# A change to a kernel

A Trainium2 kernel in Tile for eight cores. Each change is traced through the code before it is run; then its result is given, and at the end why.

## The inputs

From the reference program:

~~~python
kernel_name = 'mk_macaron_d1_jaxref_r8_a7a9cc'
~~~

The reference program's inputs, by name, type and shape, before any split over the cores:

~~~text
L0_attn_x: bfloat16 [8, 512, 128]
L0_attn_w_qkv: bfloat16 [192, 128]
L0_attn_w_proj: bfloat16 [128, 128]
L0_attn_q_gain: bfloat16 [16]
L0_ffn_router_w: bfloat16 [8, 128]
L0_ffn_rg: bfloat16 [8, 128, 512]
L0_ffn_ru: bfloat16 [8, 128, 512]
L0_ffn_rd: bfloat16 [8, 512, 128]
L0_ffn_sg: bfloat16 [128, 1024]
L0_ffn_su: bfloat16 [128, 1024]
L0_ffn_sd: bfloat16 [1024, 128]
~~~

## The kernel

This version passes the check below. Parts that the changes do not touch are left out, as marked.

~~~python
import numpy as np
import ml_dtypes
import concourse.bass as bass
from concourse import mybir
AF = mybir.ActivationFunctionType
ALU = mybir.AluOpType
AX = mybir.AxisListType
BF = mybir.dt.bfloat16
F16 = mybir.dt.float16
F32 = mybir.dt.float32
I32 = mybir.dt.int32
EPS = float(np.finfo(np.float32).eps)
GRP = [list(range(8))]
W = 64
CAP = 640.0
OFF = 1000.0
ASC = 1.0 / 64
GMAX = 21.0
def input_shard_spec():
    return {"L0_attn_x": (("core_a", "core_b", "hbm"), None, None)}
def bc(ap, axis, n):
    u = ap.unsqueeze(axis)
    shape = list(u.shape)
    shape[axis] = n
    return u.to_broadcast(shape)
def kernel(tc, ins, outs):
    nc = tc.nc
    V, A, G, T, S = nc.vector, nc.scalar, nc.gpsimd, nc.tensor, nc.sync
# ... lines 29 to 32 left out
    c16 = np.concatenate([np.eye(128), ut, np.ones((128, 128)), np.tile(np.arange(W)[None] - OFF, (128, 1)), ut - 1.0,
                          np.tile(np.arange(128)[None], (128, 1)), tok, np.tile(128.0 * np.arange(6)[None], (128, 1)),
                          np.tile((np.arange(16) > 0)[None], (128, 1))], 1).astype(np.float16)
# ... lines 36 to 39 left out
    tie = np.tile((-1e-30 * np.arange(8))[None], (128, 1))
# ... lines 41 to 43 left out
    c32 = np.concatenate([np.eye(128), cs, tie, selh, np.tile(640.0 * np.arange(8)[None], (128, 1))], 1).astype(np.float32)
# ... lines 45 to 48 left out
    with tc.sbuf_pool(name="w", bufs=1) as wp, tc.sbuf_pool(name="a", bufs=1) as ap, tc.sbuf_pool(name="s", bufs=2) as sp:
      if True:
        x0 = wp.tile([128, 4, 128], BF, name="x0")
        vpid = V.partition_id()
        dum = wp.tile([128, 1], F32, name="dum")
# ... lines 54 to 57 left out
        k16 = wp.tile([128, NC16], F16, name="k16")
        A.dma_start(out=k16[:, 0:384], in_=c16_d[:, 0:384])
        A.dma_start(out=k16[:, 384:NC16], in_=c16_d[:, 384:NC16])
        rw = wp.tile([8, 128], BF, name="rw")
        S.dma_start(out=rw[:], in_=ins["L0_ffn_router_w"][:, :])
        k32 = wp.tile([128, 212], F32, name="k32")
        A.dma_start(out=k32[:], in_=c32_d[:, :])
        tw = wp.tile([64, 5, 128], BF, name="tw")
        S.dma_start(out=tw[:, 0:3, :], in_=ins["L0_attn_w_qkv"].rearrange("(k p) h -> p k h", p=64))
        S.dma_start(out=tw[:, 3:5, :], in_=ins["L0_attn_w_proj"].rearrange("(k p) h -> p k h", p=64))
        sg = wp.tile([128, 1024], BF, name="sg")
        su = wp.tile([128, 1024], BF, name="su")
        sd = wp.tile([128, 8, 128], BF, name="sd")
# ... lines 71 to 73 left out
        gain_b = wp.tile([128, 16], BF, name="gain_b")
        S.dma_start(out=gain_b[:], in_=ins["L0_attn_q_gain"][:].unsqueeze(0).to_broadcast([128, 16]))
        pid = S.partition_id()
        rmask = wp.tile([128, 16], F32, name="rmask")
        S.dma_start(out=rmask[:], in_=tri_d[bass.ds(pid, 1), :].to_broadcast([128, 16]))
        eg = wp.tile([128, 1, 512], BF, name="eg")
        eu = wp.tile([128, 1, 512], BF, name="eu")
        ed = wp.tile([128, 4, 128], BF, name="ed")
# ... lines 82 to 84 left out
        rg = wp.tile([128, 8, 512], BF, name="rg")
        ru = wp.tile([128, 8, 512], BF, name="ru")
        rd = wp.tile([128, 8, 4, 128], BF, name="rd")
        def load_experts():
            for e in range(8):
                S.dma_start(out=rg[:, e], in_=ins["L0_ffn_rg"][e])
                S.dma_start(out=ru[:, e], in_=ins["L0_ffn_ru"][e])
                S.dma_start(out=rd[:, e], in_=ins["L0_ffn_rd"][e].rearrange("(p c) h -> p c h", c=4))
# ... lines 93 to 97 left out
        thr, rst = k16[:, o + 320:o + 326], k16[:, o + 326:o + 342]
        id16, u16, one16, iot = k16[:, 0:128], k16[:, 128:256], k16[:, 256:384], k16[:, 384:384 + W]
        QX = [ap.tile([128, 4, 128], F16, name="Q%d" % i) for i in range(2)]
        KS = [ap.tile([128, 4, 128], F16, name="K%d" % i) for i in range(2)]
# ... lines 102 to 105 left out
        va = ap.tile([128, 4, 4, 9], F16, name="va")
        G.memset(va[:], 1.0)
        rwT = wp.tile([128, 8], F32, name="rwT")
        rwb = wp.tile([128, 8], BF, name="rwb")
        rsum = wp.tile([128, 8], F32, name="rsum")
        idb = wp.tile([128, 128], BF, name="idb")
        V.tensor_copy(idb[:], id16)
        oneb = wp.tile([128, 128], BF, name="oneb")
        V.tensor_copy(oneb[:], one16)
        with tc.psum_pool(name="pp0", bufs=1) as pp0:
            pr = pp0.tile([128, 8], BF, name="pr", tag="m")
# ... lines 117 to 119 left out
            ps = pp0.tile([128, 8], F32, name="ps", tag="m2")
            T.matmul(ps[:], lhsT=oneb[:], rhs=rwb[:], start=True, stop=True)
            V.tensor_copy(rsum[:], ps[:])
        def rsqrt(v, n, iters, nm):
            *_, y = rsqrt_steps(v, n, iters, nm)
            return y
        def rsqrt_steps(v, n, iters, nm):
            y = sp.tile([128, n], F32, name="ry" + nm, tag="ry%d" % n)
            t = sp.tile([128, n], F32, name="rt" + nm, tag="rt%d" % n)
            u = sp.tile([128, n], F32, name="ru" + nm, tag="ru%d" % n)
# ... lines 130 to 142 left out
        def stats(x, nm, iters=3):
            st = sp.tile([128, 4, 6], F32, name="st" + nm, tag="st")
            mv = sp.tile([128, 4, 2], F32, name="mv" + nm, tag="mv")
            for j in range(4):
                V.bn_stats(st[:, j, :], x[:, j, :])
                V.bn_aggr(mv[:, j, :], st[:, j, :])
            vv = sp.tile([128, 8], F32, name="vv" + nm, tag="vv")
            V.tensor_scalar(vv[:, 0:4], mv[:, :, 1], 1e-5, None, ALU.add)
            V.tensor_scalar(vv[:, 4:8], mv[:, :, 1], 1.0 + EPS, EPS * 1e-5, ALU.mult, ALU.add)
            return mv, rsqrt(vv[:], 8, iters, nm)
        def centre(x, mv, nm):
            xc = sp.tile([128, 4, 128], F32, name="xc" + nm, tag="xc")
            for j in range(4):
                V.tensor_scalar(xc[:, j, :], x[:, j, :], mv[:, j, 0:1], None, ALU.subtract)
            return xc
        def ffn(x, y, nm, hi, mid=None):
            with tc.psum_pool(name="pg" + nm, bufs=2) as pg, tc.psum_pool(name="pu" + nm, bufs=2) as pu, \
                    tc.psum_pool(name="pacc" + nm, bufs=1) as pacc, tc.psum_pool(name="pm" + nm, bufs=3) as pm:
                ffn_body(x, y, nm, hi, pg, pu, pacc, pm, mid)
        def ffn_body(x, y, nm, hi, pg, pu, pacc, pm, mid):
            AD = BF if hi else F16
            asc = 1.0 if hi else ASC
            nt = 2 if hi else 1
            def small(n, shape, dt=F32):
                return sp.tile(shape, dt, name=n + nm, tag=n, bufs=1)
            mv, rs = stats(x, nm)
            xc = centre(x, mv, nm)
            xcT = sp.tile([128, 512], F32, name="xcT" + nm, tag="xcT", bufs=1)
            pt = pm.tile([128, 512], F32, name="pt" + nm, tag="m")
# ... lines 172 to 174 left out
            pl = pm.tile([128, 4, 8], F32, name="pl" + nm, tag="m")
            for j in range(4):
                T.matmul(pl[:, j, :], lhsT=xcT[:, 128 * j:128 * j + 128], rhs=rwT[:], start=True, stop=True)
            L = small("L", [128, 4, 8])
            V.tensor_tensor(L[:], pl[:], bc(tieb, 1, 4), ALU.add)
            hs = [sp.tile([128, 4, 128], F16, name="h%d" % k + nm, tag="h%d" % k, bufs=1) for k in range(nt)]
            if hi:
                h32 = sp.tile([128, 4, 128], F32, name="h32" + nm, tag="h32", bufs=1)
# ... lines 183 to 188 left out
            for k in range(nt):
                ph = pm.tile([128, 512], F16, name="ph%d" % k + nm, tag="m")
                for j in range(4):
                    T.transpose(ph[:, 128 * j:128 * j + 128], hs[k][:, j, :], id16)
                hTk = sp.tile([128, 512], F16, name="hT%d" % k + nm, tag="hT%d" % k, bufs=1)
                A.copy(hTk[:], ph[:])
# ... lines 195 to 202 left out
            V.tensor_reduce(m2[:], L2[:], axis=AX.X, op=ALU.max)
            mk = small("mk", [128, 4, 8], F16)
            V.tensor_tensor(mk[:], L[:], bc(m2[:], 2, 8), ALU.is_ge)
            pk = pm.tile([128, 96], F32, name="pk" + nm, tag="m")
            T.matmul(pk[:, 0:32], lhsT=one16, rhs=mk[:].rearrange("p j e -> p (j e)"), start=True, stop=True)
            T.matmul(pk[:, 32:64], lhsT=u16, rhs=mk[:].rearrange("p j e -> p (j e)"), start=True, stop=True)
            full = pk[:, 64:96].rearrange("p (a b e) -> p a b e", a=2, b=2)
            mk4 = mk[:].rearrange("p (a b) e -> p a b e", b=2)
            for b in range(2):
                T.matmul(full, lhsT=u16, rhs=bc(mk4[:, :, b, :], 2, 2), start=(b == 0), stop=False, skip_group_check=True)
            T.matmul(full[:, :, 1, :], lhsT=id16, rhs=mk4[:, :, 0, :], start=False, stop=False, skip_group_check=True)
            for b in range(2):
                T.matmul(full[:, 1, :, :], lhsT=one16, rhs=bc(mk4[:, 0, b, :], 1, 2), start=False, stop=(b == 1), skip_group_check=True)
            cnt = small("cnt", [128, 8])
            V.tensor_reduce(cnt[:], pk[:, 0:32].rearrange("p (j e) -> p e j", e=8), axis=AX.X, op=ALU.add)
            call = sp.tile([128, 8, 8], F32, name="call" + nm, tag="call" + nm, bufs=1)
# ... lines 219 to 222 left out
            rk = small("rk", [128, 4, 8], F16)
            V.scalar_tensor_tensor(rk[:].rearrange("p j e -> p (j e)"), mk[:].rearrange("p j e -> p (j e)"), -OFF, pk[:, 32:64], ALU.mult, ALU.add)
            flag = small("flag", [128, 1])
            V.tensor_reduce(flag[:], pk[:, 0:32], axis=AX.X, op=ALU.max)
# ... lines 227 to 230 left out
            acc = pacc.tile([128, 4, 128], F32, name="acc" + nm, tag="acc")
            uid = [0]
            def hidden(act, gT, N, wg, wu, cw):
                uid[0] += 1
                pgt = pg.tile([128, 512], F32, name="g%d" % uid[0] + nm, tag="g")
                put = pu.tile([128, 512], F32, name="u%d" % uid[0] + nm, tag="u")
# ... lines 237 to 240 left out
                sl = sp.tile([128, 512], F32 if hi else F16, name="sl%d" % uid[0] + nm, tag="sl")
                A.activation(sl[:], pgt[:], AF.Silu)
                if hi:
                    a32 = sp.tile([128, 512], F32, name="a32%d" % uid[0] + nm, tag="a32", bufs=3)
                    V.tensor_tensor(a32[:], put[:], sl[:], ALU.mult)
                    A.copy(act[0], a32[:])
                    (G if uid[0] % 2 else V).tensor_tensor(act[1], a32[:], act[0], ALU.subtract)
                else:
                    V.scalar_tensor_tensor(act[0], put[:], asc, sl[:], ALU.mult, ALU.mult)
            sgv, suv = (w[:].rearrange("p (m c) -> p c m", c=8) for w in (sg, su))
            acts = [sp.tile([128, 8, 512], AD, name="acts%d" % k + nm, tag="acts%d" % k, bufs=1) for k in range(nt)]
# ... lines 252 to 260 left out
            wd = small("wd", [128, 4, 8])
            V.tensor_tensor(wd[:], mk[:], bc(w2[:], 2, 8), ALU.mult)
            eqt = small("eqt", [128, 4, 8])
            V.tensor_tensor(eqt[:], eq[:], bc(th[:], 2, 8), ALU.mult)
# ... lines 265 to 274 left out
            for c in range(8):
                for j in range(4):
                    for k in range(nt):
                        T.matmul(acc[:, j, :], lhsT=acts[k][:, c, 128 * j:128 * j + 128], rhs=sd[:, c, :], start=(c == 0 and j == 0 and k == 0), stop=False, skip_group_check=True)
            def routed(ps, acc, first):
                n2 = nm + "p%d" % ps
                it = iot
                if ps:
                    it_t = sp.tile([128, W], F16, name="it" + n2, tag="it")
                    V.tensor_scalar(it_t[:], iot, float(W * ps), None, ALU.add)
                    it = it_t[:]
                hg = [sp.tile([128, 8, 4, W], F16, name="hg%d" % k + n2, tag="hg%d" % k, bufs=1) for k in range(nt)]
                ST = sp.tile([128, 4, 4, 128], F16, name="ST" + n2, tag="ST", bufs=1)
                ohs = []
                for j in range(4):
                    oh = sp.tile([128, 8, W], F16, name="oh" + n2, tag="oh%d" % j, bufs=1)
# ... lines 291 to 293 left out
                    for k in range(nt):
                        pd = pm.tile([128, 8, W], F32, name="pd" + n2, tag="m")
                        T.matmul(pd[:].rearrange("p e c -> p (e c)"), lhsT=hs[k][:, j, :], rhs=ohf, start=True, stop=True)
                        A.copy(hg[k][:, :, j, :], pd[:])
                for j in range(4):
                    pw = pm.tile([128, 4, 128], F16, name="pw" + n2, tag="m")
                    for q in range(4):
                        T.transpose(pw[:, q, :], ohs[j][:, 128 * q:128 * q + 128], id16)
                    A.copy(ST[:, j], pw[:])
                pws = pm.tile([128, 4, 4, 4], F32, name="pws" + n2, tag="m")
# ... lines 304 to 310 left out
                for q in range(4):
                    acs = []
                    for e in (2 * q, 2 * q + 1):
                        ac = [sp.tile([128, 4, 4 * W], AD, name="ac%d" % k + n2, tag="ac%d" % k, bufs=3) for k in range(nt)]
# ... lines 315 to 320 left out
                    pe = pm.tile([128, 4, 128], F32, name="pe" + n2, tag="m")
                    for j in range(4):
                        for c in range(4):
                            for k in range(nt):
                                for eo in range(2):
                                    T.matmul(pe[64 * eo:64 * eo + 64, j, :], lhsT=acs[eo][k][:, c, W * j:W * j + W], rhs=rd[:, 2 * q + eo, c, :], start=(j == 0 and c == 0 and k == 0), stop=(c == 3 and k == nt - 1), skip_group_check=True)
                    ev = [sp.tile([128, 4, 128], AD, name="eo%d" % k + n2, tag="eo%d" % k) for k in range(nt)]
                    if hi:
                        e32 = sp.tile([128, 4, 128], F32, name="e32" + n2, tag="e32")
# ... lines 330 to 334 left out
                    for j in range(4):
                        for k in range(nt):
                            T.matmul(acc[:, j, :], lhsT=ST[:, j, q, :], rhs=ev[k][:, j, :], start=(first and q == 0 and j == 0 and k == 0), stop=(q == 3 and k == nt - 1), skip_group_check=True)
            if mid:
                mid(pm)
            routed(0, acc, False)
            V.scalar_tensor_tensor(y[:], acc[:], 0.5 / asc, x[:], ALU.mult, ALU.add)
            fl = nc.values_load(flagi[0:1, 0:1], min_val=0, max_val=128)
            with tc.If(fl > W):
                acc2 = pacc.tile([128, 4, 128], F32, name="acc2" + nm, tag="acc")
                routed(1, acc2, True)
                V.scalar_tensor_tensor(y[:], acc2[:], 0.5 / asc, y[:], ALU.mult, ALU.add)
        i128r = wp.tile([128, 128, 8], F16, name="i128r")
        msk = wp.tile([128, 2, 128], BF, name="msk")
        w3 = tw[:].rearrange("p k (g c) -> p (k g) c", c=64)
        tab = ap.tile([64, 10, 64], F32, name="t_ab")
        tsc = ap.tile([64, 10], BF, name="t_sc")
        thp = ap.tile([64, 10], F32, name="t_thp")
        thn = ap.tile([64, 10], F32, name="t_thn")
        q1 = ap.tile([64, 10, 64], BF, name="t_q1")
        q2 = ap.tile([64, 10, 64], BF, name="t_q2")
        def tern_a():
            A.activation(tab[:], w3, AF.Abs)
        def tern_b():
            sm = ap.tile([64, 10], F32, name="t_sm")
            V.tensor_reduce(sm[:], tab[:], axis=AX.X, op=ALU.add)
            V.tensor_scalar(tsc[:], sm[:], 1.0 / 64, None, ALU.mult)
            V.tensor_scalar(tsc[:], tsc[:], float(np.float32(ml_dtypes.bfloat16(1e-8))), None, ALU.max)
            V.tensor_scalar(thp[:], tsc[:], 0.501953125, None, ALU.mult)
            V.tensor_scalar(thn[:], tsc[:], -0.501953125, None, ALU.mult)
        def tern_c():
            V.tensor_tensor(q1[:], w3, bc(thp[:], 2, 64), ALU.is_gt)
            V.tensor_tensor(q2[:], w3, bc(thn[:], 2, 64), ALU.is_lt)
        def tern_d():
            G.tensor_tensor(q1[:], q1[:], q2[:], ALU.subtract)
            G.tensor_tensor(q1[:], q1[:], bc(tsc[:], 2, 64), ALU.mult)
            G.tensor_tensor(q1[:], q1[:], w3, ALU.subtract)
            G.tensor_tensor(q1[:], q1[:], w3, ALU.add)
        def tern_e(pm):
            pt = pm.tile([128, 320], BF, name="t_pt", tag="m")
            q1v = q1[:].rearrange("p (k g) c -> p k (g c)", g=2)
            for k in range(5):
                T.transpose(pt[:, 64 * k:64 * k + 64], q1v[:, k, :], idb[0:64, 0:64])
            wT = wp.tile([128, 320], BF, name="wT")
            A.copy(wT[:], pt[:])
            return wT
        hd = nc.dram_tensor("hd", [8, 128, 1024], F16)
        ed_d = nc.dram_tensor("ed_d", [8, 5, 128, 128], F32)
        def gather(out, table, idx):
            G.indirect_dma_start(out=out, out_offset=None, in_=table, in_offset=bass.IndirectOffsetOnAxis(ap=idx, axis=0))
        def ffn_ep(x, y):
            with tc.psum_pool(name="epg", bufs=2) as pg, tc.psum_pool(name="epu", bufs=2) as pu, \
                    tc.psum_pool(name="epacc", bufs=1) as pacc, tc.psum_pool(name="epm", bufs=3) as pm:
                ET = mybir.EngineType
                with tc.manual_schedule(engines={ET.PE, ET.Activation, ET.DVE, ET.Pool}):
                    ffn_ep_body(x, y, pg, pu, pacc, pm)
        def ffn_ep_body(x, y, pg, pu, pacc, pm):
            nm = "E"
            def small(n, shape, dt=F32):
                return sp.tile(shape, dt, name=n + nm, tag=n + nm, bufs=1)
            xT = sp.tile([128, 512], BF, name="xT" + nm, tag="xT", bufs=1)
            pt = pm.tile([128, 512], BF, name="pt" + nm, tag="m")
            for j in range(4):
                T.transpose(pt[:, 128 * j:128 * j + 128], x[:, j, :], idb[:])
            A.copy(xT[:], pt[:])
            tern_a()
            pl = pm.tile([128, 4, 8], F32, name="pl" + nm, tag="m")
            for j in range(4):
                T.matmul(pl[:, j, :], lhsT=xT[:, 128 * j:128 * j + 128], rhs=rwb[:], start=True, stop=True)
            st = small("st", [128, 4, 6])
            mv = small("mv", [128, 4, 2])
            for j in range(4):
                V.bn_stats(st[:, j, :], x[:, j, :])
            for j in range(4):
                V.bn_aggr(mv[:, j, :], st[:, j, :])
            vv = small("vv", [128, 8])
            V.tensor_scalar(vv[:, 0:4], mv[:, :, 1], 1e-5, None, ALU.add)
            V.tensor_scalar(vv[:, 4:8], mv[:, :, 1], 1.0 + EPS, EPS * 1e-5, ALU.mult, ALU.add)
            ms = small("ms", [128, 4, 8])
            V.tensor_tensor(ms[:], bc(mv[:, :, 0], 2, 8), bc(rsum[:], 1, 4), ALU.mult)
            steps = rsqrt_steps(vv[:], 8, 3, nm)
            next(steps)
            V.tensor_tensor(ms[:], bc(tieb, 1, 4), ms[:], ALU.subtract)
            next(steps)
            L = small("L", [128, 4, 8])
            V.tensor_tensor(L[:], pl[:], ms[:], ALU.add)
            next(steps)
            m1 = small("m1", [128, 4])
            V.tensor_reduce(m1[:], L[:], axis=AX.X, op=ALU.max)
            next(steps)
            eq = small("eq", [128, 4, 8])
            V.tensor_tensor(eq[:], L[:], bc(m1[:], 2, 8), ALU.is_equal)
            next(steps)
            L2 = small("L2", [128, 4, 8])
            V.scalar_tensor_tensor(L2[:], eq[:], -1e30, L[:], ALU.mult, ALU.add)
            next(steps)
            m2 = small("m2", [128, 4])
            V.tensor_reduce(m2[:], L2[:], axis=AX.X, op=ALU.max)
            next(steps)
            mk = small("mk", [128, 4, 8], F16)
            V.tensor_tensor(mk[:], L[:], bc(m2[:], 2, 8), ALU.is_ge)
            *_, rs = steps
            mall = small("mall", [128, 8, 32], F16)
            hx = small("hx", [128, 4, 2, 128], F16)
            with tc.collective(replica_groups=GRP, shared_outs=[mall[:], hd[:, :, :]], sems=2) as cc:
                rm, rh = cc.sems
                inc = cc.remote_dma_broadcast_einops(mall[:], mk[:].rearrange("p j e -> p (j e)"), remote_sem=rm, repeat="R p f -> S p R f")
                h32 = small("h32", [128, 4, 128])
                for j in range(4):
                    V.tensor_scalar(h32[:, j, :], x[:, j, :], mv[:, j, 0:1], rs[:, j:j + 1], ALU.subtract, ALU.mult)
                A.copy(hx[:, :, 0, :], h32[:])
                V.tensor_tensor(hx[:, :, 1, :], h32[:], hx[:, :, 0, :], ALU.subtract)
                inc2 = cc.remote_dma_broadcast_einops(hd[:, :, :], hx[:].rearrange("p j k c -> p (j k c)"), remote_sem=rh, repeat="R p f -> S R p f")
                V.tensor_copy(i128r[:], bc(i128, 2, 8))
                cc.wait_inc(rm, inc, acquire=[mall[:]])
                cc.wait_inc(rh, inc2, acquire=[hd[:, :, :]])
            hT = []
            for k in range(2):
                ph = pm.tile([128, 512], F16, name="ph%d" % k + nm, tag="m")
                for j in range(4):
                    T.transpose(ph[:, 128 * j:128 * j + 128], hx[:, j, k, :], id16)
                hTk = sp.tile([128, 512], F16, name="hT%d" % k + nm, tag="hT%d" % k, bufs=1)
                A.copy(hTk[:], ph[:])
                hT.append(hTk)
            def gate_up(i, gT, N, wg, wu, cw):
                pgt = pg.tile([128, 512], F32, name="g" + i + nm, tag="g")
                put = pu.tile([128, 512], F32, name="u" + i + nm, tag="u")
                for dst, w in ((pgt, wg), (put, wu)):
                    for c in range(cw):
                        for k in range(2):
                            T.matmul(dst[:, N * c:N * c + N], lhsT=w(c), rhs=gT[k], start=(k == 0), stop=(k == 1))
                return pgt, put
            def product(i, gu, act, eng):
                sl = sp.tile([128, 512], F32, name="sl" + i + nm, tag="sl")
                A.activation(sl[:], gu[0][:], AF.Silu)
                a32 = sp.tile([128, 512], F32, name="a32" + i + nm, tag="a32", bufs=3)
                V.tensor_tensor(a32[:], gu[1][:], sl[:], ALU.mult)
                def split():
                    A.copy(act[0], a32[:])
                    eng.tensor_tensor(act[1], a32[:], act[0], ALU.subtract)
                return split
            sgv, suv = (w[:].rearrange("p (m c) -> p c m", c=8) for w in (sg, su))
            acts = [sp.tile([128, 8, 512], BF, name="acts%d" % k + nm, tag="acts%d" % k, bufs=1) for k in range(2)]
            def shared_gu(c):
                return gate_up("s%d" % c, [h[:] for h in hT], 512, lambda _: sgv[:, c, :], lambda _: suv[:, c, :], 1)
            def shared_prod(c, gu, eng):
                return product("s%d" % c, gu, [acts[k][:, c, :] for k in range(2)], eng)
            me = small("me", [128, 16, 2], F16)
            V.tensor_copy(me[:].rearrange("p t b -> p (t b)").unsqueeze(2), mall[:].rearrange("p r (j e) -> p (r j) e", e=8)[:, :, bass.ds(vpid, 1)])
            M2 = small("M2", [128, 16], F16)
            V.tensor_tensor(M2[:], me[:, :, 0], me[:, :, 1], ALU.add)
            Ci = small("Ci", [128, 16], F16)
            V.tensor_tensor_scan(Ci[:], one16[:, 0:16], M2[:], 0.0, ALU.mult, ALU.add)
            mt = small("mt", [128, 32, 2], F16)
            V.tensor_tensor(mt[:], tokc, bc(me[:].rearrange("p t b -> p (t b)"), 2, 2), ALU.mult)
            pr = pm.tile([128, 16, 2], F32, name="pr" + nm, tag="m")
            T.matmul(pr[:], lhsT=um1, rhs=bc(M2[:], 2, 2), start=True, stop=False, skip_group_check=True)
            T.matmul(pr[:, :, 1], lhsT=id16, rhs=me[:, :, 0], start=False, stop=False, skip_group_check=True)
            T.matmul(pr[:], lhsT=one16, rhs=bc(Ci[:], 2, 2), start=False, stop=True, skip_group_check=True)
            gu = shared_gu(0)
            gu1 = shared_gu(1)
            rk = small("rk", [128, 32], F16)
            V.tensor_copy(rk[:], pr[:].rearrange("p t b -> p (t b)"))
            ge = small("ge", [128, 32, 6], F16)
            V.tensor_tensor(ge[:], bc(rk[:], 2, 6), bc(thr, 1, 32), ALU.is_ge)
            hs_ = small("hs_", [128, 32], F16)
            with nc.allow_low_precision("small integers"):
                V.tensor_reduce(hs_[:], ge[:, :, 1:6], axis=AX.X, op=ALU.add)
            lo = small("lo", [128, 32], F16)
            V.scalar_tensor_tensor(lo[:], hs_[:], -128.0, rk[:], ALU.mult, ALU.add)
            shared_prod(0, gu, G)()
            Bs = [sp.tile([128, 128, 8], F16, name="B%d" % q + nm, tag="B%d" % q, bufs=1) for q in range(4)]
            def onehot(q):
                V.tensor_tensor(Bs[q][:], i128r[:], bc(lo[:, 8 * q:8 * q + 8], 1, 128), ALU.is_equal)
            onehot(0)
            gd = small("gd", [128, 32, 5], F16)
            V.tensor_tensor(gd[:], ge[:, :, 0:5], ge[:, :, 1:6], ALU.subtract)
            AV = small("AV", [128, 32, 2, 5], F16)
            V.tensor_tensor(AV[:], bc(gd[:], 2, 2), bc(mt[:], 3, 5), ALU.mult)
            pi = pm.tile([128, 2, 5], F32, name="pi" + nm, tag="m")
            for q in range(4):
                if q:
                    onehot(q)
                for t in range(8):
                    T.matmul(pi[:].rearrange("p c h -> p (c h)"), lhsT=Bs[q][:, :, t], rhs=AV[:, 8 * q + t].rearrange("p c h -> p (c h)"), start=(q == 0 and t == 0), stop=(q == 3 and t == 7), skip_group_check=True)
            acc = pacc.tile([128, 4, 128], F32, name="acc" + nm, tag="acc")
            def warm(n):
                for _ in range(n):
                    T.matmul(acc[:].rearrange("p j h -> p (j h)"), lhsT=id16, rhs=hT[0][:], start=True, stop=True, skip_group_check=True)
            gu2 = shared_gu(2)
            warm(5)
            idx = small("idx", [128, 5], I32)
            pis = small("pis", [128, 2, 5])
            V.tensor_copy(pis[:], pi[:])
            V.scalar_tensor_tensor(idx[:], pis[:, 1, :], 512.0, pis[:, 0, :], ALU.mult, ALU.add)
            V.tensor_copy(rg[:, 0, 0:2], idx[:, 0:2])
            load_experts()
            gx = [sp.tile([128, 256], F16, name="gx%d" % t, tag="gx%d" % t, bufs=1) for t in range(5)]
            for t in range(5):
                gather(gx[t][:], hd.rearrange("r p (j c) -> (r p j) c", c=256), idx[:, t:t + 1])
            split1 = shared_prod(1, gu1, V)
            split2 = shared_prod(2, gu2, V)
            split1()
            split2()
            tern_b()
            for i in range(2):
                V.tensor_tensor(msk[:, i, :], u16, id16, ALU.add)
            mr = small("mr", [128, 8, 32], F16)
            V.tensor_tensor(mr[:], mall[:], bc(rmask[:, 0:8], 2, 32), ALU.mult)
            mb = small("mb", [128, 8], F16)
            with nc.allow_low_precision("small integers"):
                V.tensor_reduce(mb[:], mr[:].rearrange("p r (j e) -> p e (r j)", e=8), axis=AX.X, op=ALU.add)
            pf = pm.tile([128, 4, 8], F32, name="pf" + nm, tag="m")
            full = pf[:].rearrange("p (a b) e -> p a b e", a=2)
            mk4 = mk[:].rearrange("p (a b) e -> p a b e", b=2)
            for b in range(2):
                T.matmul(full, lhsT=u16, rhs=bc(mk4[:, :, b, :], 2, 2), start=(b == 0), stop=False, skip_group_check=True)
            T.matmul(full[:, :, 1, :], lhsT=id16, rhs=mk4[:, :, 0, :], start=False, stop=False, skip_group_check=True)
            for b in range(2):
                T.matmul(full[:, 1, :, :], lhsT=one16, rhs=bc(mk4[:, 0, b, :], 1, 2), start=False, stop=False, skip_group_check=True)
            T.matmul(pf[:], lhsT=one16, rhs=bc(mb[:], 1, 4), start=False, stop=True, skip_group_check=True)
            egv, euv = (w[:, 0].rearrange("p (m c) -> p c m", c=4) for w in (eg, eu))
            eo = small("eo", [128, 5, 128])
            gTs, gus, acs, splits = {}, {}, {}, {}
            def stage_t(t):
                ph = pm.tile([128, 2, 128], F16, name="phg%d" % t + nm, tag="m")
                for k in range(2):
                    T.transpose(ph[:, k, :], gx[t][:, 128 * k:128 * k + 128], id16)
                gTs[t] = sp.tile([128, 2, 128], F16, name="gT%d" % t, tag="gT", bufs=3)
                V.tensor_copy(gTs[t][:], ph[:])
            def stage_g(t):
                gus[t] = gate_up("e%d" % t, [gTs[t][:, k, :] for k in range(2)], 128, lambda c: egv[:, c, :], lambda c: euv[:, c, :], 4)
            def stage_p(t):
                acs[t] = [sp.tile([128, 4, 128], BF, name="ace%d%d" % (k, t), tag="ac%d" % k, bufs=3) for k in range(2)]
                splits[t] = product("e%d" % t, gus[t], [a[:].rearrange("p c t -> p (c t)") for a in acs[t]], V)
            def stage_e(t):
                pe = pm.tile([128, 128], F32, name="pe%d" % t + nm, tag="m")
                for k in range(2):
                    for c in range(4):
                        T.matmul(pe[:], lhsT=acs[t][k][:, c, :], rhs=ed[:, c, :], start=(c == 0 and k == 0), stop=(c == 3 and k == 1))
                A.copy(eo[:, t, :], pe[:])
            def shared_down(c):
                for j in range(4):
                    for k in range(2):
                        T.matmul(acc[:, j, :], lhsT=acts[k][:, c, 128 * j:128 * j + 128], rhs=sd[:, c, :], start=(c == 0 and j == 0 and k == 0), stop=(c == 7 and k == 1), skip_group_check=True)
            with tc.collective(replica_groups=GRP, shared_outs=[ed_d[:, :, :, :]], sems=3) as cc:
                incs = []
                def send(t0, t1):
                    incs.append(cc.remote_dma_broadcast_einops(ed_d[:, t0:t1], eo[:, t0:t1, :], remote_sem=cc.sems[len(incs)], repeat="R p t f -> S R t p f", exact_deps=True))
                stage_t(0)
                stage_t(1)
                stage_g(0)
                stage_p(0)
                stage_t(2)
                stage_g(1)
                stage_p(1)
                splits[0]()
                stage_t(3)
                stage_g(2)
                stage_p(2)
                splits[1]()
                stage_e(0)
                stage_t(4)
                stage_g(3)
                stage_p(3)
                splits[2]()
                stage_e(1)
                send(0, 2)
                stage_g(4)
                stage_p(4)
                splits[3]()
                stage_e(2)
                shared_down(0)
                splits[4]()
                stage_e(3)
                send(2, 4)
                shared_down(1)
                gu = shared_gu(3)
                stage_e(4)
                send(4, 5)
                fr_ = small("fr_", [128, 4, 8])
                V.tensor_copy(fr_[:], pf[:])
                vs = small("vs", [128, 4, 2, 8])
                val = small("val", [128, 4, 8])
                V.scalar_tensor_tensor(val[:], fr_[:], CAP - 1, bc(e640, 1, 4), ALU.min, ALU.add)
                eq2 = small("eq2", [128, 4, 8])
                V.tensor_tensor(eq2[:], mk[:], eq[:], ALU.subtract)
                V.tensor_tensor(vs[:, :, 0, :], val[:], eq[:], ALU.mult)
                V.tensor_tensor(vs[:, :, 1, :], val[:], eq2[:], ALU.mult)
                vr2 = small("vr2", [128, 8])
                V.tensor_reduce(vr2[:], vs[:].rearrange("p j k e -> p (j k) e"), axis=AX.X, op=ALU.add)
                ri = small("ri", [128, 8], I32)
                V.tensor_copy(ri[:], vr2[:])
                tern_c()
                for i in range(3):
                    cc.wait_inc(cc.sems[i], incs[i], acquire=[ed_d[:, (0, 2, 4)[i]:(2, 4, 5)[i]]])
            rb = [sp.tile([128, 128], F32, name="rb%d" % i, tag="rb%d" % i, bufs=1) for i in range(8)]
            for i in range(8):
                gather(rb[i][:], ed_d.rearrange("r t p c -> (r t p) c"), ri[:, i:i + 1])
            tern_d()
            split = shared_prod(3, gu, V)
            for c in (4, 5, 6, 7):
                gu = shared_gu(c)
                nxt = shared_prod(c, gu, V)
                split()
                shared_down(c - 2)
                split = nxt
            split()
            for c in (6, 7):
                shared_down(c)
            dd = small("dd", [128, 4])
            V.tensor_tensor(dd[:], m2[:], m1[:], ALU.subtract)
            V.tensor_tensor(dd[:], dd[:], rs[:, 4:8], ALU.mult)
            th = small("th", [128, 4])
            A.activation(th[:], dd[:], AF.Tanh, scale=0.5)
            w12 = small("w12", [128, 4, 2])
            V.tensor_scalar(w12[:, :, 0], th[:], -0.25, 0.25, ALU.mult, ALU.add)
            V.tensor_scalar(w12[:, :, 1], th[:], 0.25, 0.25, ALU.mult, ALU.add)
            V.scalar_tensor_tensor(vs[:, :, 0, :], fr_[:], CAP, eq[:], ALU.is_lt, ALU.mult)
            V.scalar_tensor_tensor(vs[:, :, 1, :], fr_[:], CAP, eq2[:], ALU.is_lt, ALU.mult)
            ok = small("ok", [128, 8])
            V.tensor_reduce(ok[:], vs[:].rearrange("p j k e -> p (j k) e"), axis=AX.X, op=ALU.add)
            V.tensor_tensor(w12[:], w12[:], ok[:].rearrange("p (j k) -> p j k", k=2), ALU.mult)
            ys = small("ys", [128, 4, 128])
            V.scalar_tensor_tensor(ys[:], acc[:], 0.5, x[:], ALU.mult, ALU.add)
            for j in range(4):
                V.scalar_tensor_tensor(ys[:, j, :], rb[2 * j][:], w12[:, j, 0:1], ys[:, j, :], ALU.mult, ALU.add)
                V.scalar_tensor_tensor(y[:, j, :], rb[2 * j + 1][:], w12[:, j, 1:2], ys[:, j, :], ALU.mult, ALU.add)
        def attn(x, y):
            A.activation(dum[:], k32[:, 0:1], AF.Exp)
            with tc.psum_pool(name="pgu", bufs=1) as pgu, tc.psum_pool(name="pm", bufs=4) as pm:
                QT, KT = attn_prep(x, pgu, pm)
            with tc.psum_pool(name="psc", bufs=3) as psc, tc.psum_pool(name="pacc", bufs=2) as pacc:
                attn_body(x, y, QT, KT, psc, pacc)
        def attn_prep(x, pgu, pm):
            gains = ap.tile([128, 16], F32, name="gains")
            V.tensor_scalar(gains[:], gain_b[:], float(1.0 / np.sqrt(np.float32(8))), None, ALU.mult)
            gm = ap.tile([128, 1], F32, name="gm")
            V.tensor_reduce(gm[:], gain_b[:], axis=AX.X, op=ALU.max, apply_absolute_value=True)
            V.tensor_scalar(gm[:], gm[:], GMAX, None, ALU.is_gt)
            gmi = ap.tile([128, 1], I32, name="gmi")
            V.tensor_copy(gmi[:], gm[:])
            mv, rs = stats(x, "a", 2)
            h16 = ap.tile([128, 4, 128], F16, name="h16a")
            for j in range(4):
                V.tensor_scalar(h16[:, j, :], x[:, j, :], mv[:, j, 0:1], rs[:, j:j + 1], ALU.subtract, ALU.mult)
            ph = pm.tile([128, 512], F16, name="pha", tag="m")
            for j in range(4):
                T.transpose(ph[:, 128 * j:128 * j + 128], h16[:, j, :], id16)
            hT = ap.tile([128, 512], F16, name="hTa")
            A.copy(hT[:].rearrange("p (a q b) -> p a b q", a=2, b=2), ph[:].rearrange("p (a b q) -> p a b q", a=2, b=2))
            wTs.append(tern_e(pm))
            pq = pgu.tile([128, 2, 512], F32, name="pqkv", tag="gu")
            for i in range(4):
                T.matmul(pq[:, i // 2, 192 * (i % 2):192 * (i % 2) + 192], lhsT=hT[:, 128 * i:128 * i + 128], rhs=wTs[0][:, 0:192], start=True, stop=True)
            qkv = ap.tile([128, 4, 192], F32, name="qkv")
            A.copy(qkv[:].rearrange("p (a b) c -> p a (b c)", a=2), pq[:, :, 0:384])
            sq = ap.tile([128, 4, 160], F32, name="sq")
            A.activation(sq[:], qkv[:, :, 0:160], AF.Square)
            ss = ap.tile([128, 80], F32, name="ss")
            V.tensor_reduce(ss[:], sq[:].rearrange("p i (h d) -> p (i h) d", d=8), axis=AX.X, op=ALU.add)
            V.tensor_scalar(ss[:], ss[:], 1.0 / 8, EPS, ALU.mult, ALU.add)
            rr = rsqrt(ss[:], 80, 2, "qk")[:].rearrange("p (i h) -> p i h", i=4)
            V.tensor_tensor(rr[:, :, 0:16], rr[:, :, 0:16], bc(gains[:], 1, 4), ALU.mult)
            V.tensor_copy(va[:, :, :, 0:8], qkv[:, :, 160:192].rearrange("p i (g d) -> p i g d", d=8))
            qv = qkv[:].rearrange("p i (h d) -> p i h d", d=8)
            for n, lo, hi in (("k", 16, 20), ("q", 0, 16)):
                nh = hi - lo
                qn = ap.tile([128, 4, nh, 8], F32, name=n + "n")
                V.tensor_tensor(qn[:], qv[:, :, lo:hi, :], bc(rr[:, :, lo:hi], 3, 8), ALU.mult)
                t1 = ap.tile([128, 4, nh, 8], F32, name=n + "t1")
                V.tensor_tensor(t1[:], qn[:], bc(cst[:, :, 0:8], 2, nh), ALU.mult)
                t2 = ap.tile([128, 4, nh, 8], F32, name=n + "t2")
                V.tensor_tensor(t2[:, :, :, 0:4], qn[:, :, :, 4:8], bc(cst[:, :, 8:12], 2, nh), ALU.mult)
                V.tensor_tensor(t2[:, :, :, 4:8], qn[:, :, :, 0:4], bc(cst[:, :, 12:16], 2, nh), ALU.mult)
                if n == "q":
                    t1v = t1[:].rearrange("p i (g X s) d -> p (i g) X s d", X=2, s=2)
# ... lines 712 to 719 left out
            def tr(src, nm):
                p = pm.tile([128, 512], F16, name="ptr" + nm, tag="m")
                for i in range(4):
                    T.transpose(p[:, 128 * i:128 * i + 128], src[:, i, :], id16)
                return p
            KT = [ap.tile([128, 512], F16, name="KT%d" % s) for s in range(2)]
            QT = [ap.tile([128, 512], F16, name="QT%d" % s) for s in range(2)]
# ... lines 727 to 731 left out
            with tc.If(big > 0):
                for X in range(2):
                    for g in range(4):
                        for s in range(2):
                            for i in range(4):
                                n = 128 * i + 128
                                pf = pm.tile([128, 512], F32, name="pfb", tag="m")
                                T.matmul(pf[:, 0:n], lhsT=QT[X][32 * g:32 * g + 32, 128 * i:n], rhs=KT[s][32 * g:32 * g + 32, 0:n], start=True, stop=True, tile_position=(32 * g, 0))
                                fb = sp.tile([128, 512], F32, name="fb", tag="fb")
                                V.tensor_copy(fb[:, 0:n], pf[:, 0:n])
                                G.affine_select(fb[:, n - 128:n], fb[:, n - 128:n], [[-1, 128]], ALU.is_ge, -1e30, base=0, channel_multiplier=1)
                                V.tensor_reduce(QX[X][:, i, 32 * g + 9 * s + 8:32 * g + 9 * s + 9], fb[:, 0:n], axis=AX.X, op=ALU.max, negate=True)
# ... lines 744 to 746 left out
        def attn_body(x, y, QT, KT, psc, pacc):
            wT = wTs[0]
            yp = [pacc.tile([128, 2, 16, 9], F32, name="yp%d" % a, tag="acc") for a in range(2)]
            started = [False, False]
            units = [(X, gp, kt, ss_) for X in range(2) for gp in range(2)
                     for kt, ss_ in ((0, (0,)), (0, (1,)), (1, (0,)), (1, (1,)), (2, (0, 1)), (3, (0, 1)))]
            def scores(X, gp, kt, ss_):
                N = 512 - 128 * kt
                sc = psc.tile([128, 2, 512], F32, name="sc", tag="gu")
                for si, s in enumerate(ss_):
                    for gi in range(2):
                        g = 2 * gp + gi
                        T.matmul(sc[:, gi, si * N:si * N + N], lhsT=KT[s][32 * g:32 * g + 32, 128 * kt:128 * kt + 128], rhs=QT[X][32 * g:32 * g + 32, 128 * kt:512], start=True, stop=True, tile_position=(32 * g, 0))
                return sc
            ahead = [scores(*u) for u in units[:2]]
            for n, (X, gp, kt, ss_) in enumerate(units):
                N = 512 - 128 * kt
                ns = len(ss_)
                sc = ahead.pop(0)
                P = sp.tile([128, 2, 512], BF, name="P", tag="P", bufs=4)
                A.activation(P[:, :, 0:ns * N], sc[:, :, 0:ns * N], AF.Exp)
                Pv = P[:, :, 0:ns * N].rearrange("p g (s n) -> p g s n", s=ns)
                for si, s in enumerate(ss_):
                    V.tensor_tensor(Pv[:, :, si, 0:128], Pv[:, :, si, 0:128], msk[:], ALU.mult)
                if n + 2 < len(units):
                    ahead.append(scores(*units[n + 2]))
                for si, s in enumerate(ss_):
                    for gi in range(2):
                        g = 2 * gp + gi
                        h = 4 * g + 2 * X + s
                        for qt in range(kt, 4):
                            a = qt // 2
                            T.matmul(yp[a][:, qt % 2, h, :], lhsT=Pv[:, gi, si, 128 * (qt - kt):128 * (qt - kt) + 128], rhs=va[:, kt, g, :], start=not started[a], stop=(kt == qt), skip_group_check=True)
                            started[a] = True
            A.activation(dum[:], k32[:, 0:1], AF.Silu)
            yn = ap.tile([128, 4, 128], F16, name="yn")
            for a in range(2):
                rc = sp.tile([128, 2, 16], F32, name="rc", tag="rc")
# ... lines 785 to 787 left out
            py = psc.tile([128, 512], F16, name="py", tag="gu")
            for i in range(4):
                T.transpose(py[:, 128 * i:128 * i + 128], yn[:, i, :], id16)
            yT = ap.tile([128, 512], F16, name="yT")
            V.tensor_copy(yT[:], py[:])
            ysq = ap.tile([128, 512], F16, name="ysq")
            A.activation(ysq[:], py[:], AF.Square)
            pss = psc.tile([128, 4], F32, name="pss", tag="gu")
            pp = psc.tile([128, 4, 128], F32, name="pp", tag="gu")
            yv = yT[:].rearrange("p (a q b) -> p a b q", a=2, b=2)
            sv = ysq[:].rearrange("p (a q b) -> p a b q", a=2, b=2)
            for j in range(4):
                T.matmul(pss[:, j:j + 1], lhsT=sv[:, j // 2, j % 2, :], rhs=one16[:, 0:1], start=True, stop=True)
                T.matmul(pp[:, j, :], lhsT=yv[:, j // 2, j % 2, :], rhs=wT[:, 192:320], start=True, stop=True)
            vr = ap.tile([128, 4], F32, name="vr")
# ... lines 803 to 806 left out
        x1 = ap.tile([128, 4, 128], F32, name="x1")
        x2 = ap.tile([128, 4, 128], F32, name="x2")
        x3 = ap.tile([128, 4, 128], BF, name="x3")
        every = ap.tile([128, 8, 512], BF, name="every")
        wTs = []
        ffn_ep(x0, x1)
        attn(x1, x2)
        ffn(x2, x3, "g", False)
        with tc.collective(replica_groups=GRP, shared_outs=[every[:]], sems=1) as cc:
            (recv,) = cc.sems
# ... lines 817 to 821 left out
~~~

## The check

Each version is built for the chip and then run in the instruction-level simulator with its race detector on. The run must end, and the outputs must be finite and agree with the reference within bounds. A version can fail by a data race, a semaphore race, a deadlock, NaN or inf, wrong values, a read of memory that it has not written, or a refusal by the build. The simulator fills memory that was never written with NaN and refuses most reads of bytes that still belong to an earlier tile. Tile gives a tile its slot at its first write; tiles of one tag take their slots in the order in which the code first writes them, while other ready work may be reordered; a deadlock over slots is found when the kernel is built. The race detector takes semaphore waits and drains, with what follows from them, as order. Queue order serves between TensorE's matmuls and transposes, except in the row-tile case below; on another engine it does not order a compute instruction's write after an earlier compute instruction's read, whatever the distance. It also counts as data races, when nothing orders them, two engines on one PSUM bank and 32-partition quadrant, reads included; two matmuls from different row tiles of one tiling mode into one bank and quadrant; and two Pool instructions in which different Q7 cores both read or both write the same 16 partitions, the cores being counted from each operand's start partition. A wait on an engine's compute instruction covers its earlier compute instructions. Most reads of SBUF or PSUM bytes last written under another tensor's name are refused, padding included.

## Change 1, to the kernel above

~~~diff
--- before.py
+++ after.py
@@ -467,7 +467,7 @@
             def product(i, gu, act, eng):
                 sl = sp.tile([128, 512], F32, name="sl" + i + nm, tag="sl")
                 A.activation(sl[:], gu[0][:], AF.Silu)
-                a32 = sp.tile([128, 512], F32, name="a32" + i + nm, tag="a32", bufs=3)
+                a32 = sp.tile([128, 512], F32, name="a32" + i + nm, tag="a32", bufs=5)
                 V.tensor_tensor(a32[:], gu[1][:], sl[:], ALU.mult)
                 def split():
                     A.copy(act[0], a32[:])
@@ -522,7 +522,7 @@
                 for _ in range(n):
                     T.matmul(acc[:].rearrange("p j h -> p (j h)"), lhsT=id16, rhs=hT[0][:], start=True, stop=True, skip_group_check=True)
             gu2 = shared_gu(2)
-            warm(5)
+            warm(6)
             idx = small("idx", [128, 5], I32)
             pis = small("pis", [128, 2, 5])
             V.tensor_copy(pis[:], pi[:])
@@ -534,25 +534,12 @@
                 gather(gx[t][:], hd.rearrange("r p (j c) -> (r p j) c", c=256), idx[:, t:t + 1])
             split1 = shared_prod(1, gu1, V)
             split2 = shared_prod(2, gu2, V)
-            split1()
-            split2()
-            tern_b()
-            for i in range(2):
-                V.tensor_tensor(msk[:, i, :], u16, id16, ALU.add)
             mr = small("mr", [128, 8, 32], F16)
             V.tensor_tensor(mr[:], mall[:], bc(rmask[:, 0:8], 2, 32), ALU.mult)
             mb = small("mb", [128, 8], F16)
             with nc.allow_low_precision("small integers"):
                 V.tensor_reduce(mb[:], mr[:].rearrange("p r (j e) -> p e (r j)", e=8), axis=AX.X, op=ALU.add)
-            pf = pm.tile([128, 4, 8], F32, name="pf" + nm, tag="m")
-            full = pf[:].rearrange("p (a b) e -> p a b e", a=2)
-            mk4 = mk[:].rearrange("p (a b) e -> p a b e", b=2)
-            for b in range(2):
-                T.matmul(full, lhsT=u16, rhs=bc(mk4[:, :, b, :], 2, 2), start=(b == 0), stop=False, skip_group_check=True)
-            T.matmul(full[:, :, 1, :], lhsT=id16, rhs=mk4[:, :, 0, :], start=False, stop=False, skip_group_check=True)
-            for b in range(2):
-                T.matmul(full[:, 1, :, :], lhsT=one16, rhs=bc(mk4[:, 0, b, :], 1, 2), start=False, stop=False, skip_group_check=True)
-            T.matmul(pf[:], lhsT=one16, rhs=bc(mb[:], 1, 4), start=False, stop=True, skip_group_check=True)
+            tern_b()
             egv, euv = (w[:, 0].rearrange("p (m c) -> p c m", c=4) for w in (eg, eu))
             eo = small("eo", [128, 5, 128])
             gTs, gus, acs, splits = {}, {}, {}, {}
@@ -587,12 +574,23 @@
                 stage_p(0)
                 stage_t(2)
                 stage_g(1)
+                pf = pm.tile([128, 4, 8], F32, name="pf" + nm, tag="m")
+                full = pf[:].rearrange("p (a b) e -> p a b e", a=2)
+                mk4 = mk[:].rearrange("p (a b) e -> p a b e", b=2)
+                for b in range(2):
+                    T.matmul(full, lhsT=u16, rhs=bc(mk4[:, :, b, :], 2, 2), start=(b == 0), stop=False, skip_group_check=True)
+                T.matmul(full[:, :, 1, :], lhsT=id16, rhs=mk4[:, :, 0, :], start=False, stop=False, skip_group_check=True)
+                for b in range(2):
+                    T.matmul(full[:, 1, :, :], lhsT=one16, rhs=bc(mk4[:, 0, b, :], 1, 2), start=False, stop=False, skip_group_check=True)
+                T.matmul(pf[:], lhsT=one16, rhs=bc(mb[:], 1, 4), start=False, stop=True, skip_group_check=True)
                 stage_p(1)
                 splits[0]()
+                split1()
                 stage_t(3)
                 stage_g(2)
                 stage_p(2)
                 splits[1]()
+                split2()
                 stage_e(0)
                 stage_t(4)
                 stage_g(3)
@@ -626,6 +624,8 @@
                 ri = small("ri", [128, 8], I32)
                 V.tensor_copy(ri[:], vr2[:])
                 tern_c()
+                for i in range(2):
+                    V.tensor_tensor(msk[:, i, :], u16, id16, ALU.add)
                 for i in range(3):
                     cc.wait_inc(cc.sems[i], incs[i], acquire=[ed_d[:, (0, 2, 4)[i]:(2, 4, 5)[i]]])
             rb = [sp.tile([128, 128], F32, name="rb%d" % i, tag="rb%d" % i, bufs=1) for i in range(8)]
~~~

### Trace

1. The diff, hunk by hunk.
- `product`: tag "a32" goes from `bufs=3` to `bufs=5`. Each tile is [128,512] F32, 2 KiB per partition, so SBUF grows by 4 KiB per partition.
- `warm(5)` becomes `warm(6)`: one more matmul into `acc` (2 KiB, one PSUM bank).
- `split1()`, `split2()`, the `msk` writes and the whole `pf` block leave the stretch after the gathers. `tern_b()` now follows `mr`/`mb`.
- The `pf` block (pool pm, tag "m", 3 bufs) now stands between `stage_g(1)` and `stage_p(1)`. `split1()` follows `splits[0]()`, and `split2()` follows `splits[1]()`.
- The two `msk` writes on V come after `tern_c()`, before the `wait_inc` loop. No semaphore or increment count is altered.

2. Slots of "a32". Does the delayed reading exhaust the ring, given that `manual_schedule` keeps PE, Activation, DVE and Pool in written order? The first writes are in the order s0, s1, s2, e0, e1, e2, e3, e4, s3 and on.
- s0 is released at once by `shared_prod(0, gu, G)()`.
- s1 and s2 are written and stay live. e0 comes in `stage_p(0)` and e1 in `stage_p(1)`: four live (s1, s2, e0, e1) in five slots.
- `splits[0]()` releases e0 and `split1()` releases s1. `stage_p(2)` writes e2 into the slot of s0 if slots rotate: free.
- `splits[1]()` and `split2()` release e1 and s2. e3 falls on the slot of s1 (released), and e4 in `stage_p(4)` on that of s2 (released).
- s3 falls on e0's slot and s4 on e1's, both released; later the loop over c=4..7 keeps two live at a time.

With three slots e1 would have waited for a release standing behind it on V; five removes that. The ffn's own "a32" request with `bufs=3` stands under `if hi`, and the call is `ffn(x2, x3, "g", False)`, so the two counts never meet.

3. Space. The growth is 4 KiB per partition of about 208 KiB usable. The largest printed tiles are `rg`, `ru`, `rd`, `every`, `acts0`, `acts1` at 8 KiB each (48 KiB), then "a32" with its five slots (10), `B0`–`B3` (8), `P` (8), and "ac" pairs and single tiles of 1 to 4 KiB. Some allocations are left out, so an exact total cannot be formed.

4. `warm(6)`. Does the extra matmul leave something in `acc`? It uses `start=True`, with the same operands as the other five. `shared_down(0)` later issues its first matmul with `start=(c == 0 and j == 0 and k == 0)`, which clears the written bits of the whole bank over all four quadrants. The j=1..3 matmuls with start False then overwrite. The Trainium skill's PSUM page gives that bank-wide clear. No warm value survives.

5. The delayed `split1`/`split2`. Who reads `acts[k][:, 1, :]` and `[:, 2, :]`? `shared_down(1)` comes after `send(2, 4)`; `shared_down(2)` first runs in the c=4 trip. Both splits are written before those reads, so Tile sees a write and then a read and places the waits. `shared_down(0)` reads only c=0, done by the early split.

Neighbours on A: silu of `stage_p(1)`, the copy of e0, the copy of s1, silu of `stage_p(2)`, the copy of e1, the copy of s2, the copy of pe0. On V: the e1 product, subtract e0, subtract s1, the copy of phg3. Each subtract waits for an A copy whose own input, an a32, was written earlier on V. The PE work for `stage_g(2)` waits for `gT2`, copied earlier on V, and for "g" and "u" slots read in `stage_p(0)`. No wait points backward.

6. PSUM "m" slots around the moved `pf`. The sequence is now phg0, phg1, phg2, pf, phg3, pe0, phg4, pe1, pe2, pe3, pe4 in three slots, with `pf` live until `V.tensor_copy(fr_[:], pf[:])`.
- pf needs one of phg0..2 released: `stage_t(0)` ends with V's copy of phg0, issued earlier than anything waiting on `pf`.
- phg3 takes the slot of phg1, and pe0 that of phg2, both copied by V before.
- phg4 needs phg3 released: the V copy in `stage_t(3)`. pe1 needs pe0: `A.copy(eo[:, 0, :], pe[:])`, issued before. pe2 needs phg4's V copy, and pe3 and pe4 need the A copies of earlier pe tiles.

Would a strictly rotating allocator put phg4 on pf's slot? Rotation would give pf slot k and the third tile after it (phg4) slot k again, while `pf`'s release lies after `stage_e(4)`: a cycle. The passing version already held `pf` across phg0, phg1, phg2, phg3, pe0 and all the later tiles with three slots, which rotation could not do either; tile slots come from a free pool. This question closes with the allocation lines unchanged in kind: one slot pinned, two cycling.

7. `pf` contents. Its operands are `mk`, `u16`, `id16`, `one16` and `mb`. `mb` is reduced on V before `tern_b()`, and V reaches it without needing `pf`. `mall` is acquired before `mr` by `cc.wait_inc(rm, inc, acquire=[mall[:]])`. The first `full` matmul (b=0) has start True and covers all 32 columns, clearing the bank; the rest accumulate. All writes are in TensorE order on full-height operands, so no row-tile conflict arises. No other tile shares the bank while `pf` lives. `fr_` receives the same counts.

Python names: `full`, `mk4` and `pf` are function locals bound before `fr_` uses `pf`; nothing between the old and new places reads them.

8. `tern_b` and `msk`. `tern_b` reads `tab` from `tern_a` on A, long before, and writes `thp`, `thn` and `tsc`; `tern_c` on V and `tern_d` on G still follow. `msk` has one V write per half from `u16` and `id16`, both slices of `k16` starting at partition 0, so the two inputs share a quadrant. Its printed reader is the multiply by `msk[:]` in `attn_body`, after `ffn_ep` ends, on V, tracked by name. Some attention lines are left out, yet any reader in attn comes after this write in code order. The write precedes the `wait_inc` loop and touches nothing shared, so the collective's acquire lists are unaffected.

9. Collective and Pool. `send` still reads `eo` slices written by `stage_e`, in the same order with the same `incs`. The gathers and their `idx` are untouched, and no Pool instruction is added or moved: `split1` and `split2` were built with V as `eng`. The semaphore pattern is as before.

10. Weighing. The riskiest new accesses are the late readings of the s1 and s2 a32 tiles, closed by `bufs=5` against four live at most. The pinned `pf` slot is next, closed by two cycling slots whose copies all stand earlier. No race, stale read or value change was found. The small remainder lies in the unformed space total and the allocator. The forecast is a pass.

Verdict before the run: it passes the check (chance of passing: 90 in 100).

### Result

The version passed the check.

## Why change 1 passed

A near version deadlocked:

~~~text
concourse.bass_interp.DeadlockException: Deadlock detected!
Tile a32e1E_521 (needed by I-522, InstTensorTensor from kernel.py::471) is waiting for a slot of tag 'a32' of pool 's' (bufs=3); all of that tag's slots are held by a32e0E_485, a32s1E_434, a32s2E_438.
If the tiles on a line above must be live at the same time, raise bufs= for their tag or give some of them another tag.
Core 0, ins I-524, InstTensorTensor from kernel.py::474 deadlocked waiting for instruction I-522, InstTensorTensor from kernel.py::471 to start in instruction I-524
[cut]
~~~

From that version to this one:

~~~diff
--- before.py
+++ after.py
@@ -468,5 +468,5 @@
                 sl = sp.tile([128, 512], F32, name="sl" + i + nm, tag="sl")
                 A.activation(sl[:], gu[0][:], AF.Silu)
-                a32 = sp.tile([128, 512], F32, name="a32" + i + nm, tag="a32", bufs=3)
+                a32 = sp.tile([128, 512], F32, name="a32" + i + nm, tag="a32", bufs=5)
                 V.tensor_tensor(a32[:], gu[1][:], sl[:], ALU.mult)
                 def split():
~~~

The change holds products s1 and s2 open: `split1 = shared_prod(1, gu1, V)` and `split2 = shared_prod(2, gu2, V)` write their a32 tiles early, while `split1()` and `split2()` now run only after `splits[0]()` and `splits[1]()`. Each a32 stays live until its split has read it. When `stage_p(1)` writes the e1 tile, three older tiles are still live: s1, s2 and e0. That is four at once, and `bufs=5` holds them.

The near version differs in that one line, with `bufs=3`. Its message names the same tiles: a32e1E_521 waits for a slot, and all slots are held by a32e0E_485, a32s1E_434 and a32s2E_438. The release of e0 is `splits[0]()`, which the code issues after `stage_p(1)`. Under `manual_schedule` the vector engine keeps written order, so the e1 multiply stands ahead of the subtracts that would free any slot. The message shows the build's rule: a tile's first write waits until a slot of its tag is free.

Later the count does not rise again: e0 and s1 are released before `stage_p(2)`, e1 and s2 before `stage_p(3)`. In its new place `pf` still pins one of the three "m" slots, as it did before, and the other two are freed by copies issued earlier.

On a chip. No chip run of this version is shown, and a pass in the simulator leaves that open.

The trace in hindsight. The forecast was right, and step 2 decided it: four live tiles at `stage_p(1)`, with three slots too few, just as the near run reports.

Step 6 holds too. In the earlier kernel `pf` was written before `stage_t(0)` and last read by the `fr_` copy after `stage_e(4)`, so it was held across ten later tiles of tag "m" in three slots. Strict rotation would have put phg2 on the slot of `pf`, whose release stands behind phg2's own copy on V, and that kernel passed.

Step 3 formed no total; the pass settles that the 4 KiB fits. It also settles the doubt of step 6 about `pf` and phg4.

To carry over. When a change delays the last reader of tiles in a fixed-order schedule, count the tiles of that tag live at each later first write, and check that each needed release stands before that write.
